# A change to a kernel

A Trainium2 kernel in raw Bass. Each change is traced through the code before it is run; then its result is given, and at the end why.

## The inputs

From the reference program:

~~~python
kernel_name = 'mk_flamingo_gated_d2_seqx_r8_fa1d31'
~~~

The reference program's inputs, by name, type and shape:

~~~text
x: float32 [4, 512, 128]
ctx_1024: float32 [4, 77, 128]
mask_B_ik0: int32 [4]
g_xattn: float32 [2]
g_ffn: float32 [2]
L0_xattn_g1: float32 [128]
L0_xattn_b1: float32 [128]
L0_xattn_g2: float32 [128]
L0_xattn_b2: float32 [128]
L0_xattn_Wq: float32 [128, 512]
L0_xattn_Wkv: float32 [128, 1024]
L0_xattn_Wout: float32 [512, 128]
L0_xattn_bout: float32 [128]
L0_ffn_router_w: float32 [128, 8]
L0_ffn_router_b: float32 [8]
L0_ffn_w1: float32 [8, 128, 1024]
L0_ffn_w2: float32 [8, 512, 128]
L1_xattn_Wq: float32 [16, 128, 8]
L1_xattn_Wk: float32 [16, 128, 8]
L1_xattn_Wv: float32 [16, 128, 8]
L1_xattn_Wo: float32 [128, 128]
L1_ffn_W1: float32 [8, 128, 512]
L1_ffn_b1: float32 [8, 512]
L1_ffn_W2: float32 [8, 512, 128]
L1_ffn_b2: float32 [8, 128]
L1_ffn_Wr: float32 [128, 8]
L1_ffn_br: float32 [8]
~~~

## The kernel

This version passes the check below. Parts that the changes do not touch are left out, as marked.

~~~python
from collections import namedtuple
from contextlib import ExitStack
import concourse.bass as bass
from concourse import mybir
P = 128
B, S, D = 4, 512, 128
NKEY = 77
CTX = B * NKEY
NT = B * S // P
TPB = NT // B
E = 8
H0, HD0 = 8, 64
H1, HD1 = 16, 8
FFN = 512
GROUPS, HG = 4, H1 // 4
CHUNKS = ((0, P), (P, P), (2 * P, HG * NKEY - 2 * P))
EPS = 1e-5
NEG = -1.0e6
BIG = 1.0e30
RING = 4
ROWS_RING = 8
LOADED = 20
ALU = mybir.AluOpType
ACT = mybir.ActivationFunctionType
AX = mybir.AxisListType
# ... lines 26 to 30 left out
MAXSLOTS = 2 * NT + E - 1
CONST_COLS = {}
_at = 0
for _name, _n in (("ident", P), ("eps", 1), ("eps2", 1), ("ones", P), ("before", P), ("earlier_tile", P), ("same_expert", E),
                  ("lower_expert", P), ("upto_expert", E), ("row_number", P), ("slot_number", MAXSLOTS),
                  ("row_plus_1", 2), ("tile_number", 2 * NT), ("expert_rank", E), ("head_in_group", HG),
                  ("slot_edges", NT), ("key_number", NKEY), ("pad_rows_plus_nt", MAXSLOTS), ("value_rows", 3 * P)):
    CONST_COLS[_name] = (_at, _n)
    _at += _n
NCONST = _at
FIRST_CONST = P + 2
def live(step, lag, n):
    return 0 <= step - lag < n
def key_chunks(heads):
    cols = heads * NKEY
    chunks = [(a, min(P, cols - a)) for a in range(0, cols, P)]
    return chunks, [list(range(a, min(a + 4, len(chunks)))) for a in range(0, len(chunks), 4)]
def full_and_rest(group, chunks):
    full = [c for c in group if chunks[c][1] == P]
    rest = [c for c in group if chunks[c][1] < P]
    return [r for r in (full, rest) if r]
Layer = namedtuple("Layer", "n heads scale pair choices cols chunks groups slots")
def layer_plan(n, heads, scale, pair, choices):
    return Layer(n, heads, scale, pair, choices, heads * NKEY, *key_chunks(heads), choices * NT + E - 1)
def gated_stack(nc, x, ctx_rows, ctx_cols, valid_len, g_xattn, g_ffn, ln_gb, out_bias, wq0, wkv0, wout0,
                rw0, rb0, w1_0, w2_0, wqkvo1, w1_1, b1_1, w2_1, b2_1, rw1, rb1, const, out):
    with ExitStack() as stack:
        def sb(name, shape, dt=F32):
            return stack.enter_context(nc.sbuf_tensor(name, shape, dt))
        def sem(name):
            return stack.enter_context(nc.semaphore(name))
        def sems(tag, names):
            return namedtuple("Sems", names)(*[sem(f"{n}_{tag}") for n in names.split()])
        ps = stack.enter_context(nc.psum_tensor("ps", [P, 8, 512], F32))
# ... lines 65 to 106 left out
        rb = sb("rb", [P, 2, E])
        xn = sb("xn", [P, 2, D])
        xn_t = sb("xn_t", [P, 2, P])
# ... lines 110 to 117 left out
        sums_rec = sb("sums_rec", [P, P])
        heads_t = sb("heads_t", [P, 2, P])
# ... lines 120 to 122 left out
        rec = sb("rec", [P, 2, 2, H1])
# ... lines 124 to 126 left out
        xo = sb("xo", [P, RING, D])
        xo_t = sb("xo_t", [P, 2, P])
        logits = sb("logits", [P, NT, E])
# ... lines 130 to 155 left out
        xn_dram = nc.dram_tensor("xn_scratch", [B * S, D], F32, kind="Internal").ap()
        y_dram = nc.dram_tensor("y_scratch", [2 * B * S + P * MAXSLOTS, D], F32, kind="Internal").ap()
        def kc(name, rows=P):
            a, n = CONST_COLS[name]
            return k_sb[0:rows, a:a + n]
        def kcb(name, rows=P):
            a, n = CONST_COLS[name]
            return kb_sb[0:rows, a:a + n]
        ident = kc("ident")
# ... lines 165 to 168 left out
        def spread(ap, shape, axis):
            return ap.unsqueeze(axis).to_broadcast(shape)
        ld = sems("landed", "const0 const x gates small ctx wkv0 w0 w1 up0 up1 down0 down1")
        N_SMALL = 8
# ... lines 173 to 186 left out
        LAYERS = (layer_plan(0, H0, HD0 ** -0.5, 4, 1), layer_plan(1, H1, HD1 ** -0.5, 6, 2))
        xn_ps, xo_ps = ps[:, 6, 0:P], ps[:, 6, P:2 * P]
        pv_ps, logit_ps = ps[:, 7, 0:P], ps[:, 7, P:P + E]
        def score_banks(layer, i):
            hn = layer.pair
            rest = [(2 + i % 2, 2 * hn, layer.heads - 2 * hn)] if layer.heads > 2 * hn else []
            return rest + [(0, 0, hn), (1, hn, hn)]
        def n_banks(layer):
            return len(score_banks(layer, 0))
        N_PROJ = 9
        N_SCORED = N_PROJ + H0
        N_PROD = N_SCORED + H0
        def wait_copied(eng, j):
            if j < N_PROJ and j % 2:
                eng.wait_ge(prep.out_dve, j // 2 + 1)
            elif j < N_PROJ:
                eng.wait_ge(prep.out_act, j // 2 + 1)
            else:
                eng.wait_ge(prep.out_act, (N_PROJ + 1) // 2 + j - N_PROJ + 1)
        def projection(j):
            return kv_t[:, j, :] if j < 8 else k1_t[:, :]
        def dve_copy_projections(dve):
            for j in range(1, N_PROJ, 2):
                dve.wait_ge(prep.prod, j + 1)
                nc.vector.tensor_copy(projection(j), ps[:, 2 + j % 4, 0:CTX]).then_inc(prep.out_dve, 1)
        def act_copy_products(act, products):
            for j in products:
# ... lines 214 to 217 left out
                else:
                    h = (j - N_PROJ) % H0
                    value = j >= N_SCORED
                    nc.scalar.activation(
                        (vw_t if value else score_mat)[:, :, h * NKEY:(h + 1) * NKEY],
                        src.rearrange("p (b k) -> p b k", b=B), ACT.Copy,
                        scale=gate_t[:, 0:1] if value else 1.0).then_inc(prep.out_act, 1)
        def pe_products(pe, first, end):
            for j in range(first, end):
# ... lines 227 to 229 left out
                if j < 8:
                    nc.tensor.matmul(dst, wkv0_sb[:, j * P:(j + 1) * P], cn_t[:, :], start=True,
                                     stop=True).then_inc(prep.prod, 1)
                elif j < N_PROJ:
                    pe.wait_ge(ld.w1, 32)
                    nc.tensor.matmul(dst, wqkvo1_sb[:, 1, :], c_t[:, :], start=True,
                                     stop=True).then_inc(prep.prod, 1)
                else:
                    value = j >= N_SCORED
# ... lines 239 to 244 left out
                    nc.tensor.matmul(dst, w[r, h // 2, :], kv_t[r, 4 * value + h // 2, :],
                                     start=True, stop=True).then_inc(prep.prod, 1)
        def pe_turn_values(pe):
            wait_copied(pe, N_PROD - 1)
            L = LAYERS[0]
            for b in range(B):
                for g, group in enumerate(L.groups):
                    if b >= 2:
                        pe.wait_ge((prep.turned_dve, prep.turned_act)[b % 2], (b - 2) // 2 * 2 + g + 1)
                    for k, c in enumerate(group):
                        a, size = L.chunks[c]
                        last = nc.tensor.transpose(ps[0:size, 2 + 2 * (b % 2) + g, k * P:(k + 1) * P],
                                                   vw_t[:, b, a:a + size], ident)
                    last.then_inc(prep.turned, 1)
        def copy_turned(eng, copy, first, done):
            L = LAYERS[0]
            for b in range(first, B, 2):
                for g, group in enumerate(L.groups):
                    eng.wait_ge(prep.turned, b * 2 + g + 1)
                    for run in full_and_rest(group, L.chunks):
                        size, k = L.chunks[run[0]][1], run[0] - group[0]
                        last = copy(value_mat[0:size, b * 5 + run[0]:b * 5 + run[-1] + 1, :],
                                    ps[0:size, 2 + 2 * (b % 2) + g, k * P:(k + len(run)) * P
                                       ].rearrange("p (c d) -> p c d", d=D))
                    last.then_inc(done, 1)
        def pool_key_block(pool):
            pool.wait_ge(blk.kept, 1)
            for b in range(B):
                keys = slice(b * NKEY, (b + 1) * NKEY)
                nc.gpsimd.tensor_tensor(by_head(key_block, b), spread(k1_t[:, keys], [P, HG, NKEY], 1),
                                        spread(kc("head_in_group"), [P, HG, NKEY], 2), ALU.mult).then_inc(blk.keys, 1)
            pool.wait_ge(prep.turned, B * 2)
            for b in range(B):
                keys = slice(b * NKEY, (b + 1) * NKEY)
                nc.gpsimd.tensor_copy(by_head(ctx_by_head, b), spread(c_t[:, keys], [P, HG, NKEY], 1)
                                      ).then_inc(blk.keys, 1)
        def by_head(block, b):
            return block[:, b, :].rearrange("p (h k) -> p h k", k=NKEY)
        def pe_values(pe):
            pe.wait_ge(ffn[0].y, LAYERS[0].slots)
            pe.wait_ge(ffn[0].hid, LAYERS[0].slots)
            pe.wait_ge(blk.keys, 2 * B)
            for b in range(B):
                for j, (first, n) in enumerate(CHUNKS):
                    last = nc.tensor.matmul(ps[0:n, b, j * D:(j + 1) * D], ctx_by_head[:, b, first:first + n],
                                            wqkvo1_sb[:, 2, :], start=True, stop=True)
                last.then_inc(blk.made, 1)
        def value_rows(j):
            return kc("value_rows", CHUNKS[j][1])[:, j * P:(j + 1) * P]
        def dve_values(dve):
            nc.vector.tensor_scalar(wout1_g[:, :], wqkvo1_sb[:, 3, :], gate_t[:, 1:2], None, ALU.mult
                                    ).then_inc(blk.values, 1)
            for b in range(B):
                dve.wait_ge(blk.made, b + 1)
                for j, (first, n) in enumerate(CHUNKS):
                    nc.vector.tensor_tensor(value_block[0:n, b, j, :], ps[0:n, b, j * D:(j + 1) * D], value_rows(j),
                                            ALU.mult).then_inc(blk.values, 1)
        N_VALUES = 1 + 3 * B
        (ROWS, RSTD_A, NORM_A, SCORES, SOFTMAX, SUMS, VALUES, RESIDUAL, RSTD_B, NORM_B, ROUTER, LOGITS) = range(12)
        STEPS = range(NT + LOGITS)
        EARLY_STEPS = SCORES + 1
        def tiles(t, *stages):
            return [t - stage if 0 <= t - stage < NT else None for stage in stages]
        def dve_attention(dve, layer, steps):
            s, L = att, layer
            for t in steps:
# ... lines 311 to 332 left out
                if i_res is not None:
                    if i_res == 0:
                        dve.wait_ge(init.base, 1)
                    dve.wait_ge(s.pv, i_res + 1)
                    if i_log is not None:
                        dve.wait_ge(s.logit, i_log + 1)
                    nc.vector.tensor_tensor(res[:, i_res, :], pv_ps, base[:, i_res, :], ALU.add).then_inc(s.res, 1)
                if i_log is not None:
                    dve.wait_ge(s.logit, i_log + 1)
                    nc.vector.tensor_tensor(logits[:, i_log, :], logit_ps, rb[:, 0, :],
                                            ALU.add).then_inc(s.logit_out, 1)
                i, = tiles(t, SUMS)
                if i is not None:
                    dve.wait_ge(s.exp, i + 1)
                    nc.vector.tensor_reduce(rec[:, i % 2, 0, 0:L.heads],
                                            expd[i % 2][:, 0:L.cols].rearrange("p (h k) -> p h k", k=NKEY),
                                            AX.X, ALU.add).then_inc(s.sum, 1)
                    dve.wait_ge(s.sum, i + 1)
                    if i >= 2:
                        dve.wait_ge(s.normed, i - 1)
                    nc.vector.reciprocal(rec[:, i % 2, 1, 0:L.heads], rec[:, i % 2, 0, 0:L.heads]).then_inc(s.rec, 1)
                    if i == NT - 1:
                        dve.wait_ge(s.rec, i + 1)
                        dve.wait_ge(s.normed, i)
                        probabilities(nc.vector.tensor_tensor, L, i)
                if i_rows is not None:
# ... lines 359 to 373 left out
        def act_attention(act, layer, steps):
            s, L = att, layer
            v_scale, eps_a = 1.0 + EPS, kc("eps2")
            for t in steps:
# ... lines 378 to 380 left out
                if i is not None:
# ... lines 382 to 384 left out
                    nc.scalar.activation(xn_t[:, i % 2, :], xn_ps, ACT.Identity, bias=gb[:, 1:2],
                                         scale=gb[:, 0:1]).then_inc(s.xn_t, 1)
                i = i_router
                if i is not None:
                    if i >= 2:
                        act.wait_ge(s.logit, i - 1)
                    nc.scalar.copy(xo_t[:, i % 2, :], xo_ps).then_inc(s.xo_t, 1)
                i, = tiles(t, VALUES)
                if i is not None:
                    if i >= 1:
                        act.wait_ge(s.pv, i)
                    for g, group in enumerate(L.groups):
                        act.wait_ge(s.turned, i * len(L.groups) + g + 1)
# ... lines 398 to 404 left out
                if i_a is not None:
                    act.wait_ge(s.mv_a, i_a + 1)
                    nc.scalar.activation(rs[:, i_a % 4, 0:1], mv[:, i_a % 4, 1:2], ACT.Ln, bias=eps_a,
                                         scale=v_scale).then_inc(s.ln_a, 1)
                if i_b is not None:
                    act.wait_ge(s.mv_b, i_b + 1)
                    nc.scalar.activation(rs[:, 4 + i_b % 4, 0:1], mv[:, 4 + i_b % 4, 1:2], ACT.Ln,
                                         bias=kc("eps")).then_inc(s.ln_b, 1)
                if i_a is not None:
                    act.wait_ge(s.ln_a, i_a + 1)
                    nc.scalar.activation(rs[:, i_a % 4, 1:2], rs[:, i_a % 4, 0:1], ACT.Exp,
                                         scale=-0.5).then_inc(s.rs_a, 1)
                if i_b is not None:
                    act.wait_ge(s.ln_b, i_b + 1)
                    nc.scalar.activation(rs[:, 4 + i_b % 4, 1:2], rs[:, 4 + i_b % 4, 0:1], ACT.Exp,
                                         scale=-0.5).then_inc(s.rs_b, 1)
                i, = tiles(t, SOFTMAX)
                if i is not None:
# ... lines 423 to 425 left out
                    nc.scalar.activation(expd[i % 2][:, 0:L.cols], sub[:, 0:L.cols], ACT.Exp,
                                         scale=L.scale).then_inc(s.exp, 1)
        def stored(s):
            return s.stored0, s.stored1, s.stored2, s.stored3
        DVE_NORMS = NT - 4
        def norm_b(eng, tensor_scalar, i, seen):
            s = att
            eng.wait_ge(s.rs_b, seen + i + 1)
            if i >= RING:
                eng.wait_ge(s.xo_turned, seen + i - RING + 1)
                eng.wait_ge(stored(s)[i % RING], (seen + i) // RING * 16)
            tensor_scalar(xo[:, i % RING, :], res[:, i, :], mv[:, 4 + i % 4, 0:1],
                          rs[:, 4 + i % 4, 1:2], ALU.subtract, ALU.mult).then_inc(s.xo, 1)
        def probabilities(tensor_tensor, layer, i):
            e = expd[i % 2][:, 0:layer.cols].rearrange("p (h k) -> p h k", k=NKEY)
            tensor_tensor(e, e, spread(rec[:, i % 2, 1, 0:layer.heads], [P, layer.heads, NKEY], 2),
                          ALU.mult).then_inc(att.normed, 1)
        def pool_attention(pool, layer, steps):
            s, L = att, layer
            for t in steps:
                i, = tiles(t, NORM_A)
                if i is not None:
# ... lines 448 to 450 left out
                    nc.gpsimd.tensor_scalar(xn[:, i % 2, :], res[:, i, :], mv[:, i % 4, 0:1], rs[:, i % 4, 1:2],
                                            ALU.subtract, ALU.mult).then_inc(s.xn, 1)
                i, = tiles(t, NORM_B)
                if i is not None and i < DVE_NORMS:
                    norm_b(pool, nc.gpsimd.tensor_scalar, i, 0)
                i, = tiles(t, SUMS)
                if i is not None and i < NT - 1:
                    pool.wait_ge(s.rec, i + 1)
                    probabilities(nc.gpsimd.tensor_tensor, L, i)
        def pe_attention(pe, layer, steps):
# ... lines 461 to 463 left out
            def turn_probs(i, first, end):
                for g in range(first, min(end, G)):
                    if g % 2 in turned_in:
                        pe.wait_ge(s.probs_t, turned_in[g % 2] + 1)
                    turned_in[g % 2] = i * G + g
                    for k, c in enumerate(L.groups[g]):
                        a, size = L.chunks[c]
                        last = nc.tensor.transpose(ps[0:size, 4 + g % 2, k * P:(k + 1) * P],
                                                   expd[i % 2][:, a:a + size], ident)
                    last.then_inc(s.turned, 1)
            for t in steps:
                i, i_router = tiles(t, SCORES, ROUTER)
                before, router_before = tiles(t - 1, SCORES, ROUTER)
                if before is not None:
                    pe.wait_ge(s.xn_t, before + 1)
                if router_before is not None:
                    pe.wait_ge(s.xo_t, router_before + 1)
                if i is not None:
                    pe.wait_ge(s.xn, i + 1)
# ... lines 483 to 487 left out
                if i is not None:
                    pe.wait_ge(s.normed, i + 1)
                    turn_probs(i, 0, 2)
                i, = tiles(t, SCORES)
                if i is not None:
                    pe.wait_ge(s.xn_t, i + 1)
                    for bank, h, hn in score_banks(L, i):
                        n = i * n_banks(L)
# ... lines 496 to 500 left out
                        nc.tensor.matmul(dst, xn_t[:, i % 2, :],
                                         score_mat[:, i // TPB, h * NKEY:(h + hn) * NKEY],
                                         start=True, stop=True).then_inc(s.scores, 1)
                i, = tiles(t, VALUES)
                if i is not None:
# ... lines 506 to 510 left out
                if router_before is not None:
                    pe.wait_ge(s.logit_out, router_before + 1)
                if i_router is not None:
                    pe.wait_ge(s.xo_t, i_router + 1)
                    nc.tensor.matmul(logit_ps, xo_t[:, i_router % 2, :], rw[:, 0, :], start=True,
                                     stop=True).then_inc(s.logit, 1)
                if i is not None:
                    for g, group in enumerate(L.groups):
                        pe.wait_ge(s.probs_t, i * G + g + 1)
                        for c in group:
                            size = L.chunks[c][1]
                            last = nc.tensor.matmul(pv_ps, probs_t[0:size, c, :],
                                                    value_mat[0:size, i // TPB * per + c, :],
                                                    start=(c == 0), stop=(c == per - 1))
                    last.then_inc(s.pv, 1)
        heads = LAYERS[1].heads
        mix_ps, q_ps = ps[:, 6, 3 * P:4 * P], ps[:, 6, 2 * P:3 * P]
        heads_ps, sums_ps, logit1_ps = ps[:, 7, 0:P], ps[:, 7, P:2 * P], ps[:, 7, 2 * P:2 * P + E]
        SECOND_STEPS = range(-1, NT + 4)
        N_TURNS = len(CHUNKS)
        def one(i):
            return i if 0 <= i < NT else None
        def group(g):
            return slice(32 * g, 32 * g + 32)
        def below(n):
            return min(max(n, 0), NT)
        def row_groups(b):
            return ((0, 1), (1, TPB)) if b == 0 else ((b * TPB, (b + 1) * TPB),)
        def row_group_number(i):
            return 0 if i == 0 else i // TPB + 1
        STATS_A = {0: (4, 5), 1: (6, 7), **{t: (t + 6,) for t in range(2, NT - 6)}}
        def stats_a_dve(dve, i):
            s = att
            if i < TPB:
                dve.wait_ge((s.y0, s.y1, s.y2, s.y3)[i // TPB], 16)
                nc.vector.scalar_tensor_tensor(base[:, i, :], base[:, i, :], coef[:, 0, i:i + 1],
                                               res[:, i, :], ALU.mult, ALU.add).then_inc(s.base, 1)
                dve.wait_ge(s.base, i + 1)
            else:
                dve.wait_ge(s.base_pool, 2 * (i // TPB))
            nc.vector.bn_stats(stats[:, i % 2, :], base[:, i, :]).then_inc(s.st_a, 1)
            dve.wait_ge(s.st_a, NT + i + 1)
            nc.vector.bn_aggr(mv_rows[:, i, :], stats[:, i % 2, :]).then_inc(s.mv_a, 1)
        def dve_second(dve):
            s = att
            for i in range(TPB):
                stats_a_dve(dve, i)
            for t in range(0, NT + 4):
                i = one(t - 3)
                if i is not None and i >= DVE_NORMS:
                    dve.wait_ge(s.xo, NT + i)
                    norm_b(dve, nc.vector.tensor_scalar, i, NT)
                i = one(t)
                if i is not None:
                    dve.wait_ge(s.scores, 2 * NT + i + 1)
                    for half in range(2):
                        h = slice(8 * half, 8 * half + 8)
                        scores = ps[:, 2 * half:2 * half + 2, 0:HG * NKEY].rearrange("p g (h k) -> p g h k", k=NKEY)
                        nc.vector.tensor_reduce(mx[:, h].rearrange("p (g h) -> p g h", g=2), scores, AX.X,
                                                ALU.max).then_inc(s.max, 1)
                    if i >= 1:
                        dve.wait_ge(s.exp, NT + i)
                    for half in range(2):
                        h = slice(8 * half, 8 * half + 8)
                        scores = ps[:, 2 * half:2 * half + 2, 0:HG * NKEY].rearrange("p g (h k) -> p g h k", k=NKEY)
                        dve.wait_ge(s.max, NT + 2 * i + half + 1)
                        nc.vector.tensor_tensor(
                            sub[:, half * 8 * NKEY:(half + 1) * 8 * NKEY].rearrange("p (g h k) -> p g h k", g=2, k=NKEY),
                            scores, spread(mx[:, h].rearrange("p (g h) -> p g h", g=2), [P, 2, HG, NKEY], 3),
                            ALU.subtract).then_inc(s.sub, 1)
                i = one(t - 2)
                if i is not None:
                    dve.wait_ge(s.mixed, i + 1)
                    dve.wait_ge(s.q_t, below(t + 2))
                    dve.wait_ge(s.xo_t, NT + below(t - 3))
                    nc.vector.tensor_tensor(res[:, i, :], mix_ps, base[:, i, :], ALU.add).then_inc(s.res, 1)
                    dve.wait_ge(s.res, NT + i + 1)
                    nc.vector.bn_stats(stats[:, 2 + i % 2, :], res[:, i, :]).then_inc(s.st_b, 1)
                    dve.wait_ge(s.st_b, NT + i + 1)
                    if i >= 4:
                        dve.wait_ge(s.xo, NT + i - 3)
                    nc.vector.bn_aggr(mv[:, 4 + i % 4, :], stats[:, 2 + i % 2, :]).then_inc(s.mv_b, 1)
                for i in STATS_A.get(t, ()):
                    stats_a_dve(dve, i)
                i = one(t - 1)
                if i is not None:
                    dve.wait_ge(s.pv, NT + i + 1)
                    dve.wait_ge(s.rec, NT + 2 * i + 2)
                    if i >= 2:
                        dve.wait_ge(s.mixed, i - 1)
                    nc.vector.tensor_tensor(heads_t[:, i % 2, :], heads_ps, sums_rec[:, :], ALU.mult
                                            ).then_inc(s.normed, 1)
                i = one(t - 4)
                if i is not None:
                    dve.wait_ge(s.logit, NT + i + 1)
                    nc.vector.tensor_tensor(logits[:, i, :], logit1_ps, rb[:, 1, :], ALU.add).then_inc(s.logit_out, 1)
        def rstd_rows(act, b):
            s = att
            for first, end in row_groups(b):
                n = row_group_number(first)
                act.wait_ge(s.mv_a, NT + end)
                nc.scalar.activation(rs_rows[:, first:end, 0:1], mv_rows[:, first:end, 1:2], ACT.Ln, bias=kc("eps")
                                     ).then_inc(s.ln_a, 1)
                act.wait_ge(s.ln_a, NT + n + 1)
                nc.scalar.activation(rs_rows[:, first:end, 1:2], rs_rows[:, first:end, 0:1], ACT.Exp, scale=-0.5
                                     ).then_inc(s.rs_a, 1)
        def act_second(act):
            s = att
            nc.scalar.preload_act_table_set("natural_log_exp_and_others")
            rstd_rows(act, 0)
            for t in SECOND_STEPS:
                i = one(t - 1)
                if i is not None:
                    act.wait_ge(s.sub, 2 * NT + 2 * i + 2)
                    if i >= 2:
                        act.wait_ge(s.turned, 2 * NT + N_TURNS * (i - 1))
                    nc.scalar.activation(expd[i % 2][:, :], sub[:, :], ACT.Exp, scale=LAYERS[1].scale).then_inc(s.exp, 1)
                i = one(t - 3)
                if i is not None:
                    act.wait_ge(s.mv_b, NT + i + 1)
                    nc.scalar.activation(rs[:, 4 + i % 4, 0:1], mv[:, 4 + i % 4, 1:2], ACT.Ln,
                                         bias=kc("eps")).then_inc(s.ln_b, 1)
                    act.wait_ge(s.ln_b, NT + i + 1)
                    nc.scalar.activation(rs[:, 4 + i % 4, 1:2], rs[:, 4 + i % 4, 0:1], ACT.Exp,
                                         scale=-0.5).then_inc(s.rs_b, 1)
                act.wait_ge(s.xo_turned, NT + below(t - 3))
                i = one(t + 1)
                if i is not None:
                    act.wait_ge(s.xn_turned, NT + i + 1)
                    if i >= 2:
                        act.wait_ge(s.q, i - 1)
                    nc.scalar.copy(xn_t[:, i % 2, :], xn_ps).then_inc(s.xn_t, 1)
                i = one(t - 4)
                if i is not None:
                    if i >= 2:
                        act.wait_ge(s.logit, NT + i - 1)
                    nc.scalar.copy(xo_t[:, i % 2, :], xo_ps).then_inc(s.xo_t, 1)
                for j, (first, n) in enumerate(CHUNKS):
                    if j == 2:
                        i = one(t + 1)
                        if i is not None:
                            act.wait_ge(s.q, i + 1)
                            if i >= 2:
                                act.wait_ge(s.scores, 2 * NT + i - 1)
                            nc.scalar.copy(q_t[:, i % 2, :], q_ps).then_inc(s.q_t, 1)
                    i = one(t - 1)
                    if i is not None:
                        if i >= 1:
                            act.wait_ge(s.pv, NT + i)
                        turn = N_TURNS * i + j
                        act.wait_ge(s.turned, 2 * NT + turn + 1)
                        nc.scalar.copy(probs_t[0:n, GROUPS * j:GROUPS * (j + 1), :],
                                       ps[0:n, 4 + turn % 2, :].rearrange("p (g n) -> p g n", n=P)
                                       ).then_inc(s.probs_t, 1)
                i = one(t - 1)
                if i is not None:
                    act.wait_ge(s.pv, NT + i + 1)
                    if i >= 1:
                        act.wait_ge(s.normed, NT + i)
                    nc.scalar.activation(sums_rec[:, :], sums_ps, ACT.Ln).then_inc(s.rec, 1)
                    act.wait_ge(s.rec, NT + 2 * i + 1)
                    nc.scalar.activation(sums_rec[:, :], sums_rec[:, :], ACT.Exp, scale=-1.0).then_inc(s.rec, 1)
                if t % TPB == 2 and t // TPB + 1 < B:
                    rstd_rows(act, t // TPB + 1)
        def pool_rows(pool, b):
            s, t = att, slice(b * TPB, (b + 1) * TPB)
            pool.wait_ge((s.y0, s.y1, s.y2, s.y3)[b], 16)
            nc.gpsimd.tensor_tensor(base[:, t, :], base[:, t, :], spread(coef[:, 0, t], [P, TPB, D], 2),
                                    ALU.mult).then_inc(s.base_pool, 1)
            pool.wait_ge(s.base_pool, 2 * b - 1)
            nc.gpsimd.tensor_tensor(base[:, t, :], base[:, t, :], res[:, t, :], ALU.add).then_inc(s.base_pool, 1)
        def pool_second(pool):
            s = att
            for t in range(-2, NT + 3):
                i = one(t + 2)
                if i is not None:
                    pool.wait_ge(s.rs_a, NT + row_group_number(i) + 1)
                    if i >= 2:
                        pool.wait_ge(s.xn_turned, NT + i - 1)
                    nc.gpsimd.tensor_scalar(xn[:, i % 2, :], base[:, i, :], mv_rows[:, i, 0:1], rs_rows[:, i, 1:2],
                                            ALU.subtract, ALU.mult).then_inc(s.xn, 1)
                i = one(t - 3)
                if i is not None and i < DVE_NORMS:
                    norm_b(pool, nc.gpsimd.tensor_scalar, i, NT)
                if t in (-2, 0, 1):
                    pool_rows(pool, (-2, 0, 1).index(t) + 1)
        def pe_second(pe):
            s = att
            def turn_probs(i, j):
                turn = N_TURNS * i + j
                first, n = CHUNKS[j]
                if turn >= 2:
                    pe.wait_ge(s.probs_t, 2 * NT + turn - 1)
                for g in range(GROUPS):
                    last = nc.tensor.transpose(ps[0:n, 4 + turn % 2, g * P:(g + 1) * P],
                                               expd[i % 2][:, g * HG * NKEY + first:g * HG * NKEY + first + n], ident)
                last.then_inc(s.turned, 1)
            pe.wait_ge(blk.keys, B)
            pe.wait_ge(blk.values, N_VALUES)
            for t in SECOND_STEPS:
                i = one(t)
                if i is not None:
                    b = i // TPB
                    pe.wait_ge(s.q_t, i + 1)
                    if i >= 1:
                        pe.wait_ge(s.sub, 2 * NT + 2 * i)
                    for g in range(GROUPS):
                        mask_row = slice(32 * g, 32 * g + 1)
                        nc.tensor.matmul(ps[:, g, 0:HG * NKEY], kcb("ones")[mask_row, :],
                                         spread(drop[mask_row, b, :], [1, HG, NKEY], 1), start=True, stop=False)
                    for g in range(GROUPS):
                        last = nc.tensor.matmul(ps[:, g, 0:HG * NKEY], q_t[group(g), i % 2, :],
                                                key_block[group(g), b, :], start=False, stop=True)
                    last.then_inc(s.scores, 1)
                pe.wait_ge(s.q_t, below(t + 1))
                pe.wait_ge(s.xo_t, NT + below(t - 4))
                pe.wait_ge(s.res, NT + below(t - 2))
                i = one(t - 2)
                if i is not None:
                    pe.wait_ge(s.normed, NT + i + 1)
                    nc.tensor.matmul(mix_ps, heads_t[:, i % 2, :], wout1_g[:, :], start=True, stop=True
                                     ).then_inc(s.mixed, 1)
                i = one(t + 1)
                if i is not None:
                    pe.wait_ge(s.xn, NT + i + 1)
                    nc.tensor.transpose(xn_ps, xn[:, i % 2, :], ident).then_inc(s.xn_turned, 1)
                i = one(t - 4)
                if i is not None:
                    pe.wait_ge(s.xo, NT + i + 1)
                    nc.tensor.transpose(xo_ps, xo[:, i % RING, :], ident).then_inc(s.xo_turned, 1)
                i = one(t - 1)
                if i is not None:
                    pe.wait_ge(s.exp, NT + i + 1)
                    turn_probs(i, 0)
                    turn_probs(i, 1)
                i = one(t + 1)
                if i is not None:
                    pe.wait_ge(s.xn_t, NT + i + 1)
                    pe.wait_ge(s.xo_t, NT + below(t - 3))
                    nc.tensor.matmul(q_ps, wqkvo1_sb[:, 0, :], xn_t[:, i % 2, :], start=True, stop=True).then_inc(s.q, 1)
                i = one(t - 1)
                if i is not None:
                    turn_probs(i, 2)
                pe.wait_ge(s.normed, NT + below(t - 1))
                pe.wait_ge(s.logit_out, NT + below(t - 4))
                i = one(t - 4)
                if i is not None:
                    pe.wait_ge(s.xo_t, NT + i + 1)
                    nc.tensor.matmul(logit1_ps, xo_t[:, i % 2, :], rw[:, 1, :], start=True, stop=True).then_inc(s.logit, 1)
                i = one(t - 1)
                if i is not None:
                    for j, (first, n) in enumerate(CHUNKS):
                        pe.wait_ge(s.probs_t, 2 * NT + N_TURNS * i + j + 1)
                        for g in range(GROUPS):
                            nc.tensor.matmul(heads_ps[group(g), :], value_block[0:n, i // TPB, j, group(g)],
                                             probs_t[0:n, GROUPS * j + g, :], start=(j == 0), stop=(j == 2))
                    for j, (first, n) in enumerate(CHUNKS):
                        for g in range(GROUPS):
                            last = nc.tensor.matmul(sums_ps[group(g), :], value_rows(j)[:, group(g)],
                                                    probs_t[0:n, GROUPS * j + g, :], start=(j == 0), stop=(j == 2))
                    last.then_inc(s.pv, 1)
        def sp_attention(sp, layer):
            s, seen = att, layer.n * NT
            for i in range(NT):
                sp.wait_ge(s.xo, seen + i + 1)
                sp.dma_start(xn_tiles[:, i, :], xo[:, i % RING, :]).then_inc(stored(s)[i % RING], 16)
        def rows_by_act(n):
            return n // 16 * 6
        def dve_route(dve, layer):
            r, L, K, NS = rout[layer.n], layer, layer.choices, layer.slots
            done = [0]
            def link(ins):
                done[0] += 1
                ins.then_inc(r.dve, 1)
                dve.wait_ge(r.dve, done[0])
            def col(c, shape=(P, NT, E)):
                return spread(rcol[:, c, :], list(shape), 2)
            dve.wait_ge(att.logit_out, (L.n + 1) * NT)
            rank = spread(kc("expert_rank"), [P, NT, E], 1)
            cand = logits
            for k in range(K):
                link(nc.vector.tensor_reduce(rcol[:, 2 * k, :], cand[:, :, :], AX.X, ALU.max))
                link(nc.vector.tensor_tensor(rt[:, 0], cand[:, :, :], col(2 * k), ALU.is_equal))
                link(nc.vector.tensor_tensor(rt[:, 0], rt[:, 0], rank, ALU.mult))
# ... lines 795 to 802 left out
            else:
                nc.vector.tensor_tensor(pick_b[:, :, :], pick[:, 0], pick[:, 1], ALU.add).then_inc(r.picked, 1)
            if K == 1:
                nc.vector.tensor_tensor(rt[:, 2], logits[:, :, :], col(0), ALU.subtract).then_inc(r.gap, 1)
            else:
                nc.vector.tensor_tensor(rcol[:, 4, :], rcol[:, 2, :], rcol[:, 0, :], ALU.subtract).then_inc(r.gap, 1)
# ... lines 809 to 813 left out
            nc.vector.tensor_scalar(nblk_b[0:E, :], kc("ones", E), nblk[0:E, NT:NT + 1], None,
                                    ALU.mult).then_inc(r.blocks, 1)
            dve.wait_ge(r.positions, 1)
            link(nc.vector.tensor_tensor(rt[:, 0:K], spread(ps[:, 5, 0:P].rearrange("p (t e) -> p t e", e=E),
# ... lines 818 to 832 left out
            for k in range(K):
                of = slice(k * NT, (k + 1) * NT)
                nc.vector.tensor_scalar(slot_rhs[:, of, 0, 0:NS], slot_rhs[:, of, 2, 0:NS],
                                        kc("row_plus_1")[:, k:k + 1], None, ALU.mult).then_inc(r.hit, 1)
            for m in range(n - rows_by_act(n)):
                nc.vector.tensor_scalar(at_row[:, m, :], kcb("row_number"), pos_f[:, 2, m:m + 1], None,
# ... lines 839 to 842 left out
            nc.vector.scalar_tensor_tensor(ids_f[:, 1, 0:NS], by_row, 0.0, kc("pad_rows_plus_nt")[:, 0:NS],
                                           ALU.is_equal, ALU.mult).then_inc(r.apart, 1)
            dve.wait_ge(r.apart, 1)
            nc.vector.scalar_tensor_tensor(ids_f[:, 0, 0:NS], by_row, float(NT), ids_f[:, 2, 0:NS], ALU.mult, ALU.add
# ... lines 847 to 867 left out
            if K == 2:
                nc.vector.tensor_tensor(coef[:, 1, :], coef[:, 0, :], rcol[:, 7, :], ALU.mult).then_inc(fin.coef, 1)
        def act_route(act, layer):
            r = rout[layer.n]
            act.wait_ge(r.gap, 1)
            if layer.choices == 1:
                nc.scalar.activation(rt[:, 2], rt[:, 2], ACT.Exp).then_inc(r.expd, 1)
            else:
                nc.scalar.activation(rcol[:, 7, :], rcol[:, 4, :], ACT.Exp).then_inc(r.expd, 1)
            nc.scalar.preload_act_table_set(("silu_and_others", "gelu_and_others")[layer.n])
            n = layer.choices * NT
# ... lines 879 to 885 left out
            nc.scalar.activation(at_row[:, mine[0]:n, :], at_row[:, mine[0]:n, :], ACT.Relu,
                                 bias=kc("ones")[:, 0:1], scale=-1.0).then_inc(r.at_row_act, 1)
        def pool_route(pool, layer):
            r, n, NS = rout[layer.n], layer.choices * NT, layer.slots
            pool.wait_ge(r.hit, 1)
            for first in (0, n // 2):
                half = slice(first, first + n // 2)
                nc.gpsimd.tensor_tensor(slot_rhs[:, half, 1, 0:NS], slot_rhs[:, half, 2, 0:NS],
                                        spread(kc("tile_number")[:, half], [P, n // 2, NS], 2),
                                        ALU.mult).then_inc(r.tile_hit, 1)
        def pe_route(pe, layer):
            r, n, NS = rout[layer.n], layer.choices * NT, layer.slots
            flat = pick_b[:, :, :].rearrange("p t e -> p (t e)")
            pe.wait_ge(r.picked, 1)
            nc.tensor.matmul(ps[:, 5, 0:P], kcb("before"), flat, start=True, stop=False)
            nc.tensor.matmul(ps[:, 6, 0:P], flat, kcb("ones"), start=True, stop=True).then_inc(r.totals, 1)
            pe.wait_ge(r.totals, 2)
            nc.tensor.matmul(ps[0:E, 7, 0:P], kcb("same_expert"), totals[:, :], start=True,
                             stop=True).then_inc(r.counts, 1)
            nc.tensor.matmul(ps[:, 5, 0:P], totals[:, :], kcb("earlier_tile"), start=False, stop=False)
            pe.wait_ge(r.blocks, 1)
            nc.tensor.matmul(ps[:, 1, 0:E], nblk_b[0:E, :], kcb("upto_expert", E), start=True, stop=True)
            nc.tensor.matmul(ps[:, 5, 0:P], nblk_b[0:E, :], kcb("lower_expert", E), start=False,
                             stop=True).then_inc(r.positions, 1)
            pe.wait_ge(r.hit, 1 + layer.choices)
            for m in range(n):
# ... lines 912 to 919 left out
        def uses(layer, t):
            before = len(range(t % ROWS_RING, LAYERS[0].slots, ROWS_RING)) if layer.n else 0
            return 16 * (before + t // ROWS_RING)
        AHEAD = ROWS_RING - 1
# ... lines 924 to 943 left out
        def expert_numbers(eng, layer):
            numbers = []
            for first in range(0, layer.slots, LOADED):
                numbers += nc.values_load_multi_w_load_instructions(
                    exp_i[0:1, first:min(first + LOADED, layer.slots)], engines=[eng.engine], min_val=0, max_val=E - 1,
                    skip_runtime_bounds_check_because="the table is clamped to 0..E-1 where it is made")[1]
            return numbers
        def turn_bank(q):
            return ps[:, (6, 4)[q], 0:P]
        def up_bank(q):
            return ps[:, q, :]
        def gate_bank(q):
            return ps[:, (2, 7)[q], :]
        def down_bank(q):
            return ps[:, (5, 3)[q], 0:D]
# ... lines 959 to 1011 left out
        def by_chunk(row):
            return row.rearrange("p (c n) -> p c n", c=4)
        def dve_experts(dve, layer):
# ... lines 1015 to 1019 left out
            for t in range(NS + 3):
# ... lines 1021 to 1026 left out
                if live(t, 1, NS):
                    i, q = t - 1, (t - 1) % 2
                    dve.wait_ge(f.up, i + 1)
                    if L.n == 0:
# ... lines 1031 to 1033 left out
                        nc.vector.tensor_tensor(hid_t[:, i % RING], by_chunk(gate_bank(q)),
                                                by_chunk(act_a[:, q, :]), ALU.mult).then_inc(f.hid, 1)
                    else:
                        if i >= 2:
                            dve.wait_ge(f.hid, i - 1)
                        bias = b_up[:, ds(numbers[i], 1), :].rearrange("p o c -> p (o c)")
                        nc.vector.tensor_tensor(by_chunk(act_a[:, q, :]), by_chunk(up_bank(q)),
                                                spread(bias, [P, 4, P], 2), ALU.add).then_inc(f.biased, 1)
                if live(t, 3, NS):
                    i, q = t - 3, (t - 3) % ROWS_RING
# ... lines 1044 to 1048 left out
                    else:
                        nc.vector.tensor_tensor(y_out[:, q, :], down_bank(i % 2), b_down[:, ds(numbers[i], 1), :],
                                                ALU.add).then_inc(f.y, 1)
        def wait_scattered(eng, layer):
            for t in range(layer.slots - ROWS_RING, layer.slots):
                eng.wait_ge(scat[t % ROWS_RING], uses(layer, t) + 16)
        Piece = namedtuple("Piece", "first end landed count")
        PIECES = (Piece(0, 4, att.y0, 48), Piece(4, 8, att.y1, 48), Piece(8, 11, att.y2, 48), Piece(11, 14, att.y3, 48),
                  Piece(14, NT, fin.last, 32))
        POOL_PIECES = len(PIECES) - 2
        def add_second(tensor_tensor, piece, done):
            t = slice(piece.first, piece.end)
            tensor_tensor(base[:, t, :], base[:, t, :], y_second[:, t, :], ALU.add).then_inc(done, 1)
        r, f, NS = rout[1], ffn[1], LAYERS[1].slots
        TIE_WEIGHTS, TIE_STEPS = 5, 2 + E
        def dve_find_ties(dve):
            nc.vector.tensor_tensor(rt[:, 0], logits[:, :, :], spread(rcol[:, 2, :], [P, NT, E], 2),
                                    ALU.is_ge).then_inc(tie.rows, 1)
            dve.wait_ge(tie.rows, 1)
            nc.vector.tensor_reduce(tied_rows[:, :], rt[:, 0].rearrange("p t e -> p (t e)"), AX.X,
                                    ALU.add).then_inc(tie.rows, 1)
            dve.wait_ge(tie.rows, 2)
            nc.vector.tensor_scalar(tied_rows_b[:, :], tied_rows[:, :], -2.0 * NT, None, ALU.add).then_inc(tie.rows, 1)
            dve.wait_ge(tie.total, 1)
            nc.vector.tensor_copy(tied_i[:, :], ps[0:1, 0, 0:1]).then_inc(tie.number, 1)
        def pe_sum_ties(pe):
            pe.wait_ge(tie.rows, 3)
            nc.tensor.matmul(ps[0:1, 0, 0:1], tied_rows_b[:, :], kcb("ones")[:, 0:1], start=True,
                             stop=True).then_inc(tie.total, 1)
        def any_ties(eng):
            eng.wait_ge(tie.number, 1)
            number, = nc.values_load_multi_w_load_instructions(
                tied_i[0:1, 0:1], engines=[eng.engine], min_val=0, max_val=B * S * (E - 2),
                skip_runtime_bounds_check_because="a token has two to E choices")[1]
            return number > 0
        def sp_tied(sp):
            sp.dma_start(w_up[1], w1_1.rearrange("e d f -> d e f")).then_inc(ld.up1, 16)
            with sp.Fori(0, NT) as t:
                sp.wait_ge(f.turned, t + NS)
                sp.dma_start(xg[:, 0:1, :], xn_tiles[:, ds(t, 1), :]).then_inc(tie.landed, 16)
                sp.wait_ge(tie.dve, t * TIE_STEPS + (TIE_WEIGHTS + TIE_STEPS))
                sp.dma_start(out_tiles[:, ds(t, 1), :], xo[:, 0:1, :]).then_inc(fin.stored, 16)
            sp.wait_ge(fin.stored, 16 * (len(PIECES) + NT))
# ... lines 1092 to 1110 left out
        def act_tied(act):
            nc.scalar.preload_act_table_set("natural_log_exp_and_others")
            act.wait_ge(r.gap, 2)
            nc.scalar.activation(rt[:, 1], rt[:, 1], ACT.Exp).then_inc(r.expd, 1)
            nc.scalar.preload_act_table_set("gelu_and_others")
            with act.Fori(0, NT) as t:
# ... lines 1117 to 1123 left out
        def dve_tied(dve):
            nc.vector.tensor_tensor(rt[:, 1], logits[:, :, :], spread(rcol[:, 0, :], [P, NT, E], 2),
                                    ALU.subtract).then_inc(r.gap, 1)
            dve.wait_ge(r.expd, 2)
            nc.vector.tensor_tensor(rt[:, 1], rt[:, 1], rt[:, 0], ALU.mult).then_inc(tie.dve, 1)
            dve.wait_ge(tie.dve, 1)
            nc.vector.tensor_reduce(rcol[:, 5, :], rt[:, 1], AX.X, ALU.add).then_inc(tie.dve, 1)
            dve.wait_ge(tie.dve, 2)
            nc.vector.reciprocal(rcol[:, 6, :], rcol[:, 5, :]).then_inc(tie.dve, 1)
            dve.wait_ge(tie.dve, 3)
            nc.vector.tensor_scalar(rcol[:, 5, :], rcol[:, 6, :], gate_t[:, 3:4], None, ALU.mult).then_inc(tie.dve, 1)
            dve.wait_ge(tie.dve, 4)
            nc.vector.tensor_tensor(rt[:, 2], rt[:, 1], spread(rcol[:, 5, :], [P, NT, E], 2),
                                    ALU.mult).then_inc(tie.dve, 1)
            dve.wait_ge(tie.dve, 5)
            with dve.Fori(0, NT) as t:
# ... lines 1140 to 1143 left out
                for e in range(E):
                    dve.wait_ge(f.up, t * E + (e + 1 + NS))
                    dve.wait_ge(f.hid, t * E + (e + NS))
                    nc.vector.tensor_tensor(by_chunk(act_a[:, 0, :]), by_chunk(up_bank(0)),
                                            spread(b_up[:, e, :], [P, 4, P], 2), ALU.add).then_inc(f.biased, 1)
                    dve.wait_ge(f.down, t * E + (e + 1 + NS))
                    dve.wait_ge(tie.dve, t * TIE_STEPS + (TIE_WEIGHTS + 2 + e))
                    nc.vector.tensor_tensor(y_out[:, 0, :], down_bank(0), b_down[:, e, :],
                                            ALU.add).then_inc(f.y, 1)
                    dve.wait_ge(f.y, t * E + (e + 1 + NS))
                    nc.vector.scalar_tensor_tensor(xo[:, 0, :], y_out[:, 0, :], tied_coef[:, e:e + 1], xo[:, 0, :],
# ... lines 1155 to 1352 left out
def constants():
    import numpy as np
    k = np.zeros((P, NCONST), np.float32)
    def put(name, values):
        a, n = CONST_COLS[name]
        values = np.asarray(values, np.float32)
        k[:values.shape[0], a:a + n] = values
# ... lines 1360 to 1367 left out
    put("row_number", np.tile(p, (P, 1)))
    put("slot_number", np.tile(np.arange(MAXSLOTS), (P, 1)))
    put("row_plus_1", 1 + p[:, None] + P * np.arange(2)[None, :])
    put("tile_number", np.tile(np.arange(2 * NT) % NT, (P, 1)))
    put("expert_rank", np.tile(E - np.arange(E), (P, 1)))
# ... lines 1373 to 1375 left out
    put("slot_edges", np.tile(P * np.arange(NT), (P, 1)))
    put("key_number", np.tile(1 + np.arange(NKEY), (P, 1)))
# ... lines 1378 to 1381 left out
def kernel(**inputs):
# ... lines 1383 to 1416 left out
    aps = {n: nc.dram_tensor(f"in_{n}", v.shape, mybir.dt.from_np(v.dtype), kind="ExternalInput").ap()
           for n, v in arrays.items()}
    aps["out"] = nc.dram_tensor("out_dram", (P, NT * D), F32, kind="ExternalOutput").ap()
# ... lines 1420 to 1423 left out
~~~

## The check

Each version is built for the chip and then run in the instruction-level simulator with its race detector on. The run must end, and the outputs must be finite and agree with the reference within bounds. A version can fail by a data race, a semaphore race, a deadlock, NaN or inf, wrong values, a read of memory that it has not written, or a refusal by the build. The simulator fills memory that was never written with NaN and refuses most reads of bytes that still belong to an earlier tile. The race detector takes semaphore waits and drains, with what follows from them, as order. Queue order serves between TensorE's matmuls and transposes, except in the row-tile case below; on another engine it does not order a compute instruction's write after an earlier compute instruction's read, whatever the distance. It also counts as data races, when nothing orders them, two engines on one PSUM bank and 32-partition quadrant, reads included; two matmuls from different row tiles of one tiling mode into one bank and quadrant; and two Pool instructions in which different Q7 cores both read or both write the same 16 partitions, the cores being counted from each operand's start partition. A wait on an engine's compute instruction covers its earlier compute instructions. Most reads of SBUF or PSUM bytes last written under another tensor's name are refused, padding included.

## Change 1, to the kernel above

~~~diff
--- before.py
+++ after.py
@@ -568,6 +568,15 @@
                         scores = ps[:, 2 * half:2 * half + 2, 0:HG * NKEY].rearrange("p g (h k) -> p g h k", k=NKEY)
                         nc.vector.tensor_reduce(mx[:, h].rearrange("p (g h) -> p g h", g=2), scores, AX.X,
                                                 ALU.max).then_inc(s.max, 1)
+                i = one(t - 2)
+                if i is not None:
+                    dve.wait_ge(s.rec, NT + 2 * i + 2)
+                    if i >= 2:
+                        dve.wait_ge(s.mixed, i - 1)
+                    nc.vector.tensor_tensor(heads_t[:, i % 2, :], heads_ps, sums_rec[:, :], ALU.mult
+                                            ).then_inc(s.normed, 1)
+                i = one(t)
+                if i is not None:
                     if i >= 1:
                         dve.wait_ge(s.exp, NT + i)
                     for half in range(2):
@@ -592,14 +601,6 @@
                     nc.vector.bn_aggr(mv[:, 4 + i % 4, :], stats[:, 2 + i % 2, :]).then_inc(s.mv_b, 1)
                 for i in STATS_A.get(t, ()):
                     stats_a_dve(dve, i)
-                i = one(t - 1)
-                if i is not None:
-                    dve.wait_ge(s.pv, NT + i + 1)
-                    dve.wait_ge(s.rec, NT + 2 * i + 2)
-                    if i >= 2:
-                        dve.wait_ge(s.mixed, i - 1)
-                    nc.vector.tensor_tensor(heads_t[:, i % 2, :], heads_ps, sums_rec[:, :], ALU.mult
-                                            ).then_inc(s.normed, 1)
                 i = one(t - 4)
                 if i is not None:
                     dve.wait_ge(s.logit, NT + i + 1)
@@ -625,6 +626,15 @@
                     if i >= 2:
                         act.wait_ge(s.turned, 2 * NT + N_TURNS * (i - 1))
                     nc.scalar.activation(expd[i % 2][:, :], sub[:, :], ACT.Exp, scale=LAYERS[1].scale).then_inc(s.exp, 1)
+                i = one(t - 2)
+                if i is not None:
+                    act.wait_ge(s.pv, NT + i + 1)
+                    act.wait_ge(s.logit_out, NT + below(t - 4))
+                    if i >= 1:
+                        act.wait_ge(s.normed, NT + i)
+                    nc.scalar.activation(sums_rec[:, :], sums_ps, ACT.Ln).then_inc(s.rec, 1)
+                    act.wait_ge(s.rec, NT + 2 * i + 1)
+                    nc.scalar.activation(sums_rec[:, :], sums_rec[:, :], ACT.Exp, scale=-1.0).then_inc(s.rec, 1)
                 i = one(t - 3)
                 if i is not None:
                     act.wait_ge(s.mv_b, NT + i + 1)
@@ -662,14 +672,6 @@
                         nc.scalar.copy(probs_t[0:n, GROUPS * j:GROUPS * (j + 1), :],
                                        ps[0:n, 4 + turn % 2, :].rearrange("p (g n) -> p g n", n=P)
                                        ).then_inc(s.probs_t, 1)
-                i = one(t - 1)
-                if i is not None:
-                    act.wait_ge(s.pv, NT + i + 1)
-                    if i >= 1:
-                        act.wait_ge(s.normed, NT + i)
-                    nc.scalar.activation(sums_rec[:, :], sums_ps, ACT.Ln).then_inc(s.rec, 1)
-                    act.wait_ge(s.rec, NT + 2 * i + 1)
-                    nc.scalar.activation(sums_rec[:, :], sums_rec[:, :], ACT.Exp, scale=-1.0).then_inc(s.rec, 1)
                 if t % TPB == 2 and t // TPB + 1 < B:
                     rstd_rows(act, t // TPB + 1)
         def pool_rows(pool, b):
@@ -725,6 +727,21 @@
                 pe.wait_ge(s.q_t, below(t + 1))
                 pe.wait_ge(s.xo_t, NT + below(t - 4))
                 pe.wait_ge(s.res, NT + below(t - 2))
+                i = one(t + 1)
+                if i is not None:
+                    pe.wait_ge(s.xn, NT + i + 1)
+                    nc.tensor.transpose(xn_ps, xn[:, i % 2, :], ident).then_inc(s.xn_turned, 1)
+                i = one(t - 4)
+                if i is not None:
+                    pe.wait_ge(s.xo, NT + i + 1)
+                    nc.tensor.transpose(xo_ps, xo[:, i % RING, :], ident).then_inc(s.xo_turned, 1)
+                i = one(t - 1)
+                if i is not None:
+                    pe.wait_ge(s.exp, NT + i + 1)
+                    turn_probs(i, 0)
+                    turn_probs(i, 1)
+                pe.wait_ge(s.xn_t, NT + below(t + 2))
+                pe.wait_ge(s.xo_t, NT + below(t - 3))
                 i = one(t - 2)
                 if i is not None:
                     pe.wait_ge(s.normed, NT + i + 1)
@@ -732,21 +749,6 @@
                                      ).then_inc(s.mixed, 1)
                 i = one(t + 1)
                 if i is not None:
-                    pe.wait_ge(s.xn, NT + i + 1)
-                    nc.tensor.transpose(xn_ps, xn[:, i % 2, :], ident).then_inc(s.xn_turned, 1)
-                i = one(t - 4)
-                if i is not None:
-                    pe.wait_ge(s.xo, NT + i + 1)
-                    nc.tensor.transpose(xo_ps, xo[:, i % RING, :], ident).then_inc(s.xo_turned, 1)
-                i = one(t - 1)
-                if i is not None:
-                    pe.wait_ge(s.exp, NT + i + 1)
-                    turn_probs(i, 0)
-                    turn_probs(i, 1)
-                i = one(t + 1)
-                if i is not None:
-                    pe.wait_ge(s.xn_t, NT + i + 1)
-                    pe.wait_ge(s.xo_t, NT + below(t - 3))
                     nc.tensor.matmul(q_ps, wqkvo1_sb[:, 0, :], xn_t[:, i % 2, :], start=True, stop=True).then_inc(s.q, 1)
                 i = one(t - 1)
                 if i is not None:
~~~

### Trace

1. The diff, hunk by hunk.
   - DVE: `heads_t = heads_ps * sums_rec` (bank 7, `s.rec`, `s.mixed`, `s.normed`) now runs for tile t-2, between `s.max` and `s.sub`.
   - DVE: the old block for tile t-1 goes, and with it `dve.wait_ge(s.pv, NT + i + 1)`. It stood just before the `logit1_ps` read.
   - ACT: Ln and Exp into `sums_rec` (reads bank 7) move to tile t-2 after `s.exp`, with an added `s.logit_out` wait. The old block for t-1 goes.
   - PE: the bank 6 transposes and `turn_probs` 0 and 1 move ahead of `mix_ps`. The `xn_t` and `xo_t` waits become unconditional and precede `mix_ps`.

2. Does the moved DVE multiply still follow the `heads_ps` matmuls? At t=2, i=0, it waits `s.rec >= NT+2`. ACT makes those two increments after `act.wait_ge(s.pv, NT + 1)`. The wait on `s.rec` carries the `s.pv` order with it, and also ends ACT's bank 7 read. `heads_t[:, i % 2]` is guarded by `s.mixed >= i-1`. This read is ordered.

3. ACT's Ln at t=5, i=3, waits `s.pv >= NT+4` and `s.logit_out >= NT+1`, so logits of tile 0 have been read. PE's next bank 7 write at step 5 is logit(1), behind `pe.wait_ge(s.normed, NT + below(4))`, which covers tile 3. DVE's normed(3) follows `s.rec`. `sums_rec` is reused only after `s.normed >= NT+i`. Ordered.

4. Bank 6 at t=5. PE waits for q_t(5), xo_t(0) and res(2), then transposes xn(6) and xo(1). ACT waits `s.xo_turned >= NT+2` before reading `xn_ps`. PE then waits `s.xn_t >= NT+7` and `s.xo_t >= NT+2` before mix(3) and q(6). DVE reads `mix_ps` after `s.q_t >= 7`, which is after ACT's last read there. Step 6 opens with `s.res >= NT+4`, covering that read. Bank 6 closes.

5. Is there a cycle? At middle step t, ACT's exp(t-1) needs sub(t-1), from DVE's previous step. Ln(t-2) needs pv(t-2), logit_out(t-5) and normed(t-3), all from step t-1. DVE's normed(t-2) needs only that ACT pair, then PE's mix(t-2) needs normed(t-2) plus xn_t(t+1). ACT reaches xn_t after the transposes that PE now issues earlier. DVE's residual waits for mix(t-2) and q_t(t+1), both reachable. In the first trip, t=-1, `below(1)` asks for xn_t(0), which ACT makes at t=-1. In the last heads trips, normed(NT-1) runs at DVE t=NT+1, PE's mix at the same t, and all loops extend to NT+3. No cycle appears.

6. The removed `s.pv` wait leaves one more bank 7 reader: `nc.vector.tensor_tensor(logits[:, i, :], logit1_ps, ...)`, tile t-4, behind `dve.wait_ge(s.logit, NT + i + 1)`. What keeps it from PE's writes to `heads_ps` and `sums_ps`, the same bank and quadrants?
   At t=4, PE waits `s.logit_out >= NT + below(0) = NT`, already met by the first layer. It issues logit(0) with `s.logit` reaching NT+1, then, after `s.probs_t`, the matmuls of heads(3) and sums(3), and only then increments `s.pv` to NT+4.
   Before the change, DVE at t=4 waited `s.pv >= NT+4` for normed(3) ahead of logit_out(0), so the read came after those matmuls.

7. With the change, DVE at t=4 runs max(4), normed(2), sub(4), the residual of tile 2, statistics, then logit_out(0). Its waits reach mix(2), q_t(5), xo_t(0) and logit(0), none of them pv(3). In the other direction, heads(3) waits for probs_t(3) from ACT. ACT at t=4 waits only `s.logit_out >= NT + below(0)`, also NT. So heads(3) does not wait for logit_out(0) either.

8. The Trainium skill's PSUM page counts a TensorE write with a VectorE read of one bank and quadrant as a collision even at disjoint columns. `logit1_ps` is columns 256 to 263 of bank 7, and heads and sums fill 0 to 255 over all four quadrants. The pair is unordered both ways, and repeats for later t up to NT, while heads(t-1) exists.

9. Weighing: the moved multiply, Ln and bank 6 work close, and no deadlock shows. The remaining fault is the bank 7 pair logit_out(t-4) against heads(t-1), first at t=4. A detector that judges by semaphore order should report it on any schedule. The forecast is a data race by PSUM bank conflict.

Verdict before the run: it fails with a data race (chance of passing: 4 in 100).

### Result

The version failed with a data race.

~~~text
PsumBankConflict: PSUM bank conflict (core 0): DVE READ(ps) and the earlier PE WRITE(ps) both use PSUM bank 7, partitions 0-31, and nothing orders them: the earlier instruction is PE instruction #815 and engine DVE is only synchronized with PE instructions through #798.
Prior Instruction I-4350 :  PE Matmult out=[dt.float32@ps_set+3712:[[4096, 32], [1, 128]]] in=[dt.float32@probs_t_set+512:[[1536, 128], [1, 128]], dt.float32@k_sb_set+1131:[[1387, 128], [1, 32]]] start_tensor_calc=False stop_tensor_calc=False tile_size=(128, 32) tile_position=(0, 0) 
Current Instruction I-8162 : DVE TensorTensor wait:S[logit_att]>=17 out=[dt.float32@logits_set:[[128, 128], [1, 8]]] in=[dt.float32@ps_set+3840:[[4096, 128], [1, 8]], dt.float32@rb_set+8:[[16, 128], [1, 8]]] op=AluOpType.add  update:S[logit_out_att]++1
~~~

## Trying a fix

Steps 6 to 8 found this. Offset 3840 is `logit1_ps`, read at `logit_att` 17; PE #815 writes `sums_ps` at offset 3712, while DVE is synchronized only through PE #798. The read needs the dropped `s.pv` order back, for heads(t-1).

~~~diff
--- before.py
+++ after.py
@@ -605,4 +605,5 @@
                 if i is not None:
                     dve.wait_ge(s.logit, NT + i + 1)
+                    dve.wait_ge(s.pv, NT + below(t))
                     nc.vector.tensor_tensor(logits[:, i, :], logit1_ps, rb[:, 1, :], ALU.add).then_inc(s.logit_out, 1)
         def rstd_rows(act, b):
~~~

At step t the count NT + below(t) covers sums(t-1), and PE's next bank 7 write waits for logit_out(t-4). ACT's Ln(t-1) waits for it too. The new risk is a cycle, but pv(t-1) needs only normed(t-2), issued earlier on DVE, and the probs_t copies of ACT step t. The clamp serves the last steps. No second fault shows, though left-out lines and the moved bank 6 work leave some doubt. Chance of passing: 92 in 100.

The patched version passed the check.

The run confirms that the patched version passes; it was not run on a chip. The patch cures the fault. With it, DVE ends step t, from t=4 on, behind the matmuls of tile t-1. A wait for `s.logit_out` on PE before the `heads_ps` matmuls is another place, untested. In the forecast, "needs only normed(t-2)" is false: PE also waits there for `s.logit_out`, up to tile t-5, among others.

## Why change 1 failed

The rule is in the Trainium skill's PSUM page and in the detector: a TensorE write and a VectorE read may not meet in one bank and quadrant, disjoint columns included. Before the change, the `s.pv` wait of normed(t-1), which stood ahead of the logit read on DVE, protected these lines. A chip could raise `PSUM_COLLISION` and read wrong logits (not run).

The trace in hindsight. Steps 6 and 7 decided it: they followed the removed `s.pv` wait to the logit read, and found both directions open at t=4. The columns in step 8, 256 to 263 against 0 to 255, recount correctly. Step 5 has two false phrases. One is "all loops extend to NT+3": `pool_second` runs `range(-2, NT + 3)` and ends at NT+2, which is past its last `norm_b`, tile NT-5 at t=NT-2, because `i < DVE_NORMS` leaves the last four tiles to DVE. The other is "needs only that ACT pair": the moved multiply also waits for `s.mixed` at `i - 1`, that is mix(t-4), and it stands on DVE behind max(t), which waits for `s.scores`. PE issues mix(t-4) at step t-2 and scores(t) at the head of step t, so no cycle comes of it. The finding depends on neither phrase. The patched version keeps the moved multiply, the Ln and Exp and the bank 6 order, which supports steps 2 to 5, apart from those phrases. No wait that steps 6 and 7 weigh stands in left-out lines.

To carry over. When a block moves to a later pipeline step and its semaphore wait leaves the old place, check every later instruction on that engine that relied on the wait, here a read of other columns in the same PSUM bank, against the other engine's writes in both directions.
